# A change to a kernel

A Trainium2 kernel in raw Bass. Each change is traced through the code before it is run; then its result is given, and at the end why.

## The inputs

From the reference program:

~~~python
kernel_name = 'mk_prb_d1_jaxref_r2_11a9bf'
_drawn_inputs = setup_inputs
def setup_inputs(seed: int=0):
    np.random.seed(seed)
    _w = jnp.asarray
    def _L0_attn_setup():
        import jax, jax.numpy as jnp
        import numpy as np
        B, S, E = (2, 1024, 512)
        H, W_SIZE = (16, 128)
        D = E // H
        key = jax.random.key(seed)
        ks = jax.random.split(key, 7)
        std = 1.0 / np.sqrt(E)
        return {'x': jax.random.normal(ks[0], (B, S, E), dtype=jnp.float32), 'Wq': jax.random.normal(ks[1], (E, E), dtype=jnp.float32) * std, 'bq': jax.random.normal(ks[2], (E,), dtype=jnp.float32) * std, 'Wk': jax.random.normal(ks[3], (E, E), dtype=jnp.float32) * std, 'bk': jax.random.normal(ks[4], (E,), dtype=jnp.float32) * std, 'Wv': jax.random.normal(ks[5], (E, E), dtype=jnp.float32) * std, 'bv': jax.random.normal(ks[6], (E,), dtype=jnp.float32) * std}
    _L0_attn_in = _L0_attn_setup()
    def _L0_ffn_setup():
        import math
        import jax, jax.numpy as jnp
        import numpy as np
        CAPACITY_FACTOR = 1.25
        key = jax.random.key(seed)
        ks = jax.random.split(key, 5)
        B, S, H, F, E = (4, 2048, 512, 512, 32)
        scale_in = 1.0 / math.sqrt(H)
        scale_mid = 1.0 / math.sqrt(F)
        return {'x': jax.random.normal(ks[0], (B, S, H), dtype=jnp.float32), 'w_router': jax.random.normal(ks[1], (H, E), dtype=jnp.float32) * scale_in, 'w_gate': jax.random.normal(ks[2], (E, H, F), dtype=jnp.float32) * scale_in, 'w_up': jax.random.normal(ks[3], (E, H, F), dtype=jnp.float32) * scale_in, 'w_down': jax.random.normal(ks[4], (E, F, H), dtype=jnp.float32) * scale_mid}
    _L0_ffn_in = _L0_ffn_setup()
    _d = {'L0_attn_x': _L0_attn_in['x'], 'L0_attn_Wq': _L0_attn_in['Wq'], 'L0_attn_bq': _L0_attn_in['bq'], 'L0_attn_Wk': _L0_attn_in['Wk'], 'L0_attn_bk': _L0_attn_in['bk'], 'L0_attn_Wv': _L0_attn_in['Wv'], 'L0_attn_bv': _L0_attn_in['bv'], 'L0_ffn_w_router': _L0_ffn_in['w_router'], 'L0_ffn_w_gate': _L0_ffn_in['w_gate'], 'L0_ffn_w_up': _L0_ffn_in['w_up'], 'L0_ffn_w_down': _L0_ffn_in['w_down']}
    _x0 = _d['L0_attn_x']
    _d['L0_attn_x'] = jax.random.normal(jax.random.fold_in(jax.random.key(seed), 1), (8, 1024, 512), dtype=_x0.dtype)
    del _x0
    return _d
def setup_inputs(seed=0):
    import zlib
    import numpy as np
    out = dict(_drawn_inputs(seed))
    spreads = {}
    factors = {'L0_attn_Wq': 2.833, 'L0_attn_bq': 8.0, 'L0_attn_bk': 8.0, 'L0_attn_bv': 8.0}
    for name, (base, spread) in spreads.items():
        noise = np.random.default_rng([zlib.crc32(name.encode()), seed]).standard_normal(out[name].shape)
        drawn = base * np.exp(spread * noise) if base else spread * noise
        out[name] = jnp.asarray(drawn.astype(out[name].dtype))
    for name, factor in factors.items():
        out[name] = (out[name] * factor).astype(out[name].dtype)
    return out
~~~

## The kernel

This version passes the check below. Parts that the changes do not touch are left out, as marked.

~~~python
from contextlib import ExitStack
import numpy as np
import concourse.bass as bass
from concourse import mybir
ALU = mybir.AluOpType
ACT = mybir.ActivationFunctionType
F32 = mybir.dt.float32
F32R = mybir.dt.float32r
BF16 = mybir.dt.bfloat16
U32 = mybir.dt.uint32
I32 = mybir.dt.int32
P = 128
class Once:
    def __init__(self, engine):
        self.engine = engine
        self.passed = {}
    def wait_ge(self, sem, value):
        if value > self.passed.get(id(sem), 0):
            self.passed[id(sem)] = value
            self.engine.wait_ge(sem, value)
def build(nc, x, Wq, bq, Wk, bk, Wv, bv, w_router, w_gate, w_up, w_down, out):
    B, S, E = x.shape
    H = 16
    D = E // H
    CH = E // D
    HT = S // CH
    BAND = 128
    TOK = B * S
    NX, _, FF = w_gate.shape
    CAP = -(-5 * TOK // (4 * NX))
    SLOTS = NX * CAP
    KT = E // P
    QH = 4
    QT = QH * HT
    NQ = TOK // QT
    QB = H // QH
    NT = S // P
    NS = NQ * NT
    TT = P // CH
    TPQ = QT // P
    NTOK = TOK // P
# ... lines 42 to 48 stand in the diff
    RS = 4
    wide_of = [min(P, CAP - r * P) for r in range(NR)]
    HALF, LAST = E // 2, NR - 1
    assert wide_of[LAST] == P // 2
    SCALE = float(D) ** -0.5
    FAR = float(1 << 20)
    TERMS = ((0, 0), (0, 1), (1, 0))
    assert BAND == P and QT == 256 and TT == 8 and FF == E and E == 512
    x_rows = x.rearrange("b s e -> (b s) e")
# ... lines 58 to 64 stand in the diff
        first = max(T - 1, 0)
        return first, min(T + 2, NT) - first
    turn_list = [(s, jj) for s in range(NS) for jj in range(window(s % NT)[1])]
    turn_no = {key: n for n, key in enumerate(turn_list)}
    turned_count = {}
    moved = [0, 0]
# ... lines 71 to 84 stand in the diff
        def sb(name, shape, dt=F32, c=None):
            return (c or ctx).enter_context(nc.sbuf_tensor(name, shape, dt))
        def ps(name, shape):
            return ctx.enter_context(nc.psum_tensor(name, shape, F32))
        p_score = ps("p_score", [P, 2, 512])
        p_turn = ps("p_turn", [P, 2, 512])
        p_att = ps("p_att", [P, 512])
        p_proj = ps("p_proj", [P, 2, 512])
        p_misc = ps("p_misc", [P, 512])
        token_of = sb("token_of", [P, NR, NX], U32)
        gate_of = sb("gate_of", [P, NR, NX])
        half_row_of = sb("half_row_of", [P, NX], U32)
        which_half = sb("which_half", [P, 1])
        ident = sb("ident", [P, P])
        slot_of = sb("slot_of", [P, NTOK], U32)
        id_gate = sb("id_gate", [P, NTOK, 2])
        c1 = ctx.enter_context(ExitStack())
        def sb1(name, shape, dt=F32):
            return sb(name, shape, dt, c1)
        wt = sb1("wt", [P, 3, 2, KT, E], F32R)
        q_land = sb1("q_land", [96, CH, QT], F32R)
        ks = [sb1("ks0", [96, CH, QT], F32R)]
        stage = sb1("stage", [P, 2, KT, QT])
        bias_v = sb1("bias_v", [P, E])
        xt = sb1("xt", [P, 2, KT, QT], F32R)
        xn = sb1("xn", [P, TPQ, E])
        res = sb1("res", [P, XR, E])
        prob = sb1("prob", [P, SR, 3 * P])
        ks.append(sb1("ks1", [96, CH, QT], F32R))
        bias = sb1("bias", [P, 3, KT])
        wr = sb1("wr", [P, KT, NX])
        wr_parts = sb1("wr_parts", [P, KT, 2, NX], F32R)
        mask = sb1("mask", [P, CH, 3 * TT])
        qn = sb1("qn", [96, QT, CH], F32R)
        row_max = sb1("row_max", [P, 2, NT, QH])
        vsum = sb1("vsum", [P, 2, NT], F32R)
        far_pick = sb1("far_pick", [2 * NT, NT])
        ones2 = sb1("ones2", [P, 2])
        stats = sb1("stats", [P, TPQ, 6])
        moments = sb1("moments", [P, TPQ, 2])
        rstd = sb1("rstd", [P, TPQ])
        veps = sb1("veps", [P, TPQ])
        newton = sb1("newton", [P, TPQ])
        tri = sb1("tri", [P, P], BF16)
        ones_bf = sb1("ones_bf", [P, P], BF16)
        ex_iota = sb1("ex_iota", [P, NX])
        logitT = sb1("logitT", [2 * NX, QT])
        logit = sb1("logit", [P, TPQ, NX])
        logit_lo = sb1("logit_lo", [P, TPQ, NX])
        top = sb1("top", [P, TPQ, 8])
        top_i = sb1("top_i", [P, TPQ, 8], U32)
        top_f = sb1("top_f", [P, TPQ])
        ntop = sb1("ntop", [P, TPQ])
        expl = sb1("expl", [P, TPQ, NX])
        expsum = sb1("expsum", [P, TPQ])
        onehot = sb1("onehot", [P, 2, NX], BF16)
        seen = sb1("seen", [P, 2, NX], BF16)
        pos_junk = sb1("pos_junk", [P, TPQ, NX])
        pos = sb1("pos", [P, TPQ])
        rej = sb1("rej", [P, TPQ])
        slot_f = sb1("slot_f", [P, TPQ])
        probT = sb1("probT", [P, PR, QH * P])
        vn = sb1("vn", [P, 2, NT, P])
        attT = sb1("attT", [P, 4 * P])
        far_e = sb1("far_e", [P, 4 * P])
        neg_max = sb1("neg_max", [P, 2, NT, QH])
        e_out = sb1("e_out", [P, 2, NT, QH])
        row_sum = sb1("row_sum", [P, 2, NT, QH])
        den = sb1("den", [P, 2, NT, QH])
        rden = sb1("rden", [P, 2, NT, QH])
        n_out = sb1("n_out", [P, NT, QH])
# ... lines 156 to 162 stand in the diff
        tab_rows = q_land[0:NX, :, :].bitcast(F32).rearrange("n c t -> n (c t)")[:, 0:2 * NR * P]
        c1.close()
        xg = sb("xg", [P, 2, NR, E])
        wraw_first = sb("wraw_first", [P, RE, KT, FF])
        xe = [sb("xe0", [P, 2, KT, CAP], F32R)]
        wsplit_first = sb("wsplit_first", [P, RS - 1, 2, KT, FF], F32R)
        yb = sb("yb", [P, 2, NR, E])
        xe.append(sb("xe1", [P, 2, KT, CAP], F32R))
        wraw_rest = sb("wraw_rest", [P, RW - RE, KT, FF])
        wsplit_rest = sb("wsplit_rest", [P, 1, 2, KT, FF], F32R)
        sg = sb("sg", [P, 2, CAP])
        hid = sb("hid", [P, 2, KT, CAP])
        hparts = sb("hparts", [P, 2, KT, LAST * P], F32R)
        wraw = [wraw_first[:, i] for i in range(RE)] + [wraw_rest[:, i] for i in range(RW - RE)]
        wsplit = [wsplit_first[:, i] for i in range(RS - 1)] + [wsplit_rest[:, 0]]
        s_const, s_tab, s_bv, s_wr = sem("s_const"), sem("s_tab"), sem("s_bv"), sem("s_wr")
        s_wraw = [sem(f"s_wraw{i}") for i in range(3)]
        s_wturn, s_whi, s_wlo = sem("s_wturn"), sem("s_whi"), sem("s_wlo")
        s_pick, s_rsplit = sem("s_pick"), sem("s_rsplit")
        s_x = [sem(f"s_x{i}") for i in range(XR)]
        s_stats, s_mom, s_veps, s_seed = sem("s_stats"), sem("s_mom"), sem("s_veps"), sem("s_seed")
        s_newton, s_xn, s_resadd = sem("s_newton"), sem("s_xn"), sem("s_resadd")
        s_sum = [sem(f"s_sum{i}") for i in range(XR)]
        s_xnst = [sem(f"s_xnst{i}") for i in range(TPQ)]
        s_xturn, s_xhi, s_xlo = sem("s_xturn"), sem("s_xhi"), sem("s_xlo")
        s_proj, s_pout, s_phi, s_plo = sem("s_proj"), sem("s_pout"), sem("s_phi"), sem("s_plo")
        s_projv, s_vadd, s_vst = sem("s_projv"), sem("s_vadd"), sem("s_vst")
        s_q = [sem(f"s_q{i}") for i in range(3)]
        s_k = [[sem(f"s_k{i}{j}") for j in range(3)] for i in range(2)]
        s_v = [sem(f"s_v{i}") for i in range(2)]
        s_copy = sem("s_copy")
        s_logit, s_logT, s_logturn, s_route = sem("s_logit"), sem("s_logT"), sem("s_logturn"), sem("s_route")
        s_expl, s_place, s_scatter = sem("s_expl"), sem("s_place"), sem("s_scatter")
        s_score, s_masked, s_negm = sem("s_score"), sem("s_masked"), sem("s_negm")
        s_exp, s_eout, s_turn = sem("s_exp"), sem("s_eout"), sem("s_turn")
        s_turned = [sem("s_turned_act"), sem("s_turned_dve")]
        s_pv, s_att = sem("s_pv"), sem("s_att")
# ... lines 200 to 213 stand in the diff
        s_hhi, s_hlo, s_down, s_y = sem("s_hhi"), sem("s_hlo"), sem("s_down"), sem("s_y")
        ROUTE = 18
        R_LO, R_LOGIT, R_MAX, R_NTOP, R_IDX, R_TOPF, R_HOT, R_SEEN, R_POS, R_REJ, R_SLOTF, R_SLOT, R_GATE = (
            1, 2, 3, 5, 6, 8, 9, 11, 13, 15, 16, 17, 18)
        N_CONST = 27
        LAST_Q = NS - NT
        def xe_bank(n):
            return p_proj[:, (n + 1) % 2, :] if n < NR else p_misc[:]
        turn_banks = [p_turn[:, 0, :], p_turn[:, 1, :], p_score[:, 0, :], p_score[:, 1, :]]
        def wait_hi(w, i):
            if i < 2:
                w.wait_ge(s_first, 2 * i + 1)
            else:
                w.wait_ge(s_ehi, i - 1)
        def wait_lo(w, i):
            x_, which = divmod(i, 3)
            if i < 2:
                w.wait_ge(s_first, 2 * i + 2)
            elif which == 2:
                w.wait_ge(s_eloP, x_ + 1)
            else:
                w.wait_ge(s_eloD, 2 * (x_ - 1) + which + 1)
        def landing(q, which):
            return (q_land, s_q, 0, 1, 2) if which == 0 else (ks[q % 2], s_k[q % 2], 0, 2, 1)
        def wide(v):
            return v.unsqueeze(2).broadcast_to([P, 4 * QH, D])
        def cols(v):
            return v.rearrange("p (n d) -> p n d", d=D)
        def tg(v):
            return v.rearrange("p t g -> p (t g)")
        def pe_program(engine):
            w = Once(engine)
            e = engine
            def turn_weights(i):
                w.wait_ge(s_const, N_CONST)
                w.wait_ge(s_wraw[i], 32)
                src = raw_qkv[i].rearrange("p (t e) -> p t e", t=KT)
                for k in range(KT):
                    if i:
                        w.wait_ge(s_whi, KT * (i - 1) + k + 1)
                        w.wait_ge(s_wlo, KT * (i - 1) + k + 1)
# ... lines 255 to 447 left out
            def turn_table():
# ... lines 449 to 451 left out
                for r in range(NR):
# ... lines 453 to 456 left out
            def turn_xe(x_, r):
                wd = wide_of[r]
                n = NR * x_ + r
                w.wait_ge(s_xg[x_ % 2], 16 * NR * (x_ // 2 + 1))
                if x_ == 0:
                    w.wait_ge(s_vadd, TPQ * NQ)
                    w.wait_ge(s_token, 1)
# ... lines 464 to 474 left out
            def gate_up(x_, f):
                n = x_ * KT + f
                for which, bank, done in ((0, p_score, s_gate), (1, p_turn, s_up)):
                    i = 3 * x_ + which
                    split_done(i)
                    w.wait_ge(s_xehi, NR * (x_ + 1))
                    w.wait_ge(s_xelo, NR * (x_ + 1))
# ... lines 482 to 492 left out
            ybank = [p_proj[:, 0, :], p_proj[:, 1, :], p_att[:]]
            def down(x_):
                i = 3 * x_ + 2
                for r in range(NR):
                    wd = wide_of[r]
                    n = NR * x_ + r
                    if r == 0:
                        split_done(i)
                    if n >= 3:
                        w.wait_ge(s_y, n - 2)
                    elif n == 2:
                        w.wait_ge(s_att, 2 * NQ)
                    else:
                        w.wait_ge(s_xehi, NR)
                        w.wait_ge(s_xelo, NR)
                    if r == LAST:
                        for f in range(KT):
                            for h in range(2):
                                m = e.matmul(ybank[n % 3][h * wd:(h + 1) * wd, 0:HALF],
                                             hid[:, x_ % 2, f, r * P:r * P + wd],
                                             wraw[i % RW][:, f, h * HALF:(h + 1) * HALF],
                                             start=f == 0, stop=f == KT - 1, skip_group_check=True)
                    else:
                        for j in range(3 * KT):
# ... lines 517 to 519 left out
                            m = e.matmul(ybank[n % 3][:, :], hparts[:, a, f, r * P:(r + 1) * P],
# ... lines 521 to 558 left out
        def act_program(engine):
# ... lines 560 to 652 left out
            def attention_done():
# ... lines 654 to 667 left out
                for r in range(XR):
                    w.wait_ge(s_sum[r], 16 * (NTOK // XR))
# ... lines 670 to 685 left out
            def split_hi(i):
                w.wait_ge(s_ew[i % RW], 16 * (i // RW + 1))
                if i >= RS:
                    x_, which = divmod(i - RS, 3)
                    if which == 2:
                        w.wait_ge(s_down, NR * (x_ + 1))
# ... lines 692 to 694 left out
            def xe_hi(x_, r):
                wd = wide_of[r]
                w.wait_ge(s_xeT, NR * x_ + r + 1)
                if x_ >= 2:
                    w.wait_ge(s_up, KT * (x_ - 1))
                e.activation(xe[x_ % 2][:, 0, :, r * P:r * P + wd],
                             xe_bank(NR * x_ + r)[:, 0:KT * wd].rearrange("p (k t) -> p k t", k=KT), ACT.Copy).then_inc(s_xehi, 1)
            def silu_and_hi(x_, f):
# ... lines 703 to 708 left out
                w.wait_ge(s_down, NR * x_)
                e.activation(hparts[:, 0, f, :], hid[:, x_ % 2, f, 0:LAST * P], ACT.Copy).then_inc(s_hhi, 1)
# ... lines 711 to 745 left out
        def dve_program(engine):
            w = Once(engine)
            e = engine
            def norm_stats(tt):
                j, r = tt % TPQ, tt % XR
                w.wait_ge(s_x[r], 16 * (tt // XR + 1))
                w.wait_ge(s_xn, tt - TPQ + 1)
                e.bn_stats(stats[:, j, :], res[:, r, :]).then_inc(s_stats, 1)
                w.wait_ge(s_stats, tt + 1)
                e.bn_aggr(moments[:, j, :], stats[:, j, :]).then_inc(s_mom, 1)
            def norm_scale(q):
                w.wait_ge(s_mom, TPQ * (q + 1))
                w.wait_ge(s_newton, 12 * q)
                e.tensor_scalar(veps[:], moments[:, :, 1], 1e-5, None, ALU.add).then_inc(s_veps, 1)
                w.wait_ge(s_veps, q + 1)
                w.wait_ge(s_xn, TPQ * q)
                e.tensor_scalar(rstd[:].bitcast(I32), veps[:].bitcast(I32), -0.5, float(0x5F3759DF), ALU.mult,
                                ALU.add).then_inc(s_seed, 1)
            def layer_norm(tt):
# ... lines 765 to 770 left out
                e.tensor_scalar(xn[:, j, :], res[:, tt % XR, :], moments[:, j, 0:1], rstd[:, j:j + 1], ALU.subtract,
                                ALU.mult).then_inc(s_xn, 1)
# ... lines 773 to 789 left out
            def v_add(q, t):
# ... lines 791 to 793 left out
                e.tensor_tensor(stage_v[:, t, :], p_proj[:, t, :], bias_v[:], ALU.add).then_inc(s_vadd, 1)
            def logits(q):
# ... lines 796 to 800 left out
                e.tensor_tensor(logit[:], both[:, :, 0, :], logit_lo[:], ALU.add).then_inc(s_route, 1)
            def choose(q):
# ... lines 803 to 808 left out
                e.tensor_scalar(ntop[:], top[:, :, 0], -1.0, None, ALU.mult).then_inc(s_route, 1)
# ... lines 810 to 819 left out
            def place(q):
# ... lines 821 to 823 left out
                if q:
                    e.tensor_tensor(seen[:, new, :], seen[:, 1 - new, :], onehot[:, 0, :],
                                    ALU.add).then_inc(s_route, 1)
# ... lines 827 to 829 left out
                e.tensor_tensor(seen[:, new, :], seen[:, new, :], onehot[:, 1, :], ALU.add).then_inc(s_route, 1)
                w.wait_ge(s_place, q + 1)
                for t in range(TPQ):
                    e.tensor_tensor_reduce(pos_junk[:, t], onehot[:, t, :], p_misc[:, t * NX:(t + 1) * NX], 1.0, 0.0,
                                           ALU.mult, ALU.add, pos[:, t:t + 1]).then_inc(s_route, 1)
                w.wait_ge(s_route, base + R_POS + TPQ - 1)
                e.tensor_scalar(rej[:], pos[:], float(CAP), FAR, ALU.is_gt, ALU.mult).then_inc(s_route, 1)
                e.scalar_tensor_tensor(out=slot_f[:], in0=top_f[:], scalar=float(CAP), in1=pos[:], op0=ALU.mult,
                                       op1=ALU.add).then_inc(s_route, 1)
                w.wait_ge(s_route, base + R_SLOTF)
                e.scalar_tensor_tensor(out=slot_of[:, tiles], in0=slot_f[:], scalar=-1.0, in1=rej[:], op0=ALU.add,
                                       op1=ALU.add).then_inc(s_route, 1)
# ... lines 842 to 850 left out
            def masked(s, g):
# ... lines 852 to 861 left out
                if g == 0 and q >= 2:
                    w.wait_ge(s_norm, 8 * (q - 1))
                e.tensor_tensor_reduce(
                    prob[:, slot, 0:CH * wd].rearrange("p (t c) -> p c t", c=CH),
                    p_score[:, g % 2, 0:CH * wd].rearrange("p (c t) -> p c t", c=CH),
                    mask[:, :, m_lo:m_lo + wd], 1.0, 0.0, ALU.mult, ALU.max,
# ... lines 868 to 874 left out
            def far_weigh(s):
# ... lines 876 to 881 left out
                w.wait_ge(s_norm, 4 * h)
                e.tensor_tensor(cols(far_e[:]), cols(p_misc[:]), wide(eo), ALU.mult).then_inc(s_fare, 1)
                w.wait_ge(s_dsum, 2 * h + 2)
                e.reciprocal(tg(rden[:, par, four, :]), tg(den[:, par, four, :])).then_inc(s_den, 1)
            def far_add(s):
# ... lines 887 to 889 left out
                e.tensor_tensor(far_e[:], p_misc[:], far_e[:], ALU.add).then_inc(s_add, 1)
# ... lines 891 to 926 left out
            def table_out():
                w.wait_ge(s_tabturn, 1)
                for r in range(NR):
                    e.tensor_copy(token_of[:, r, :], p_proj[:, 0, 2 * r * NX:(2 * r + 1) * NX])
                    e.tensor_copy(gate_of[:, r, :], p_proj[:, 0, (2 * r + 1) * NX:(2 * r + 2) * NX])
                e.tensor_scalar(half_row_of[:], p_proj[:, 0, 2 * LAST * NX:(2 * LAST + 1) * NX], 2.0, which_half[:, 0:1],
                                ALU.mult, ALU.add).then_inc(s_token, 1)
            def attention_done():
                w.wait_ge(s_score, NS * QH)
                w.wait_ge(s_exp, NS * 2)
                w.wait_ge(s_turn, len(turn_list))
                w.wait_ge(s_projv, TPQ * NQ)
                w.wait_ge(s_logit, NQ)
                w.wait_ge(s_place, NQ)
                w.wait_ge(s_scatter, 16 * NTOK)
                w.wait_ge(s_vsum, NQ)
                w.wait_ge(s_vturn, NQ)
                w.wait_ge(s_copy, 4 * NQ)
                for r in range(XR):
                    w.wait_ge(s_sum[r], 16 * (NTOK // XR))
                for j in range(TPQ):
                    w.wait_ge(s_xnst[j], 16 * NQ)
                w.wait_ge(s_vst, 16 * NQ)
                w.wait_ge(s_pv, NS)
            def split_lo(i):
                x_, which = divmod(i, 3)
                if which == 2:
                    return
                wait_hi(w, i)
                e.tensor_tensor(wsplit[i % RS][:, 1], wraw[i % RW], wsplit[i % RS][:, 0].bitcast(F32),
                                ALU.subtract).then_inc(s_eloD, 1)
            def xe_lo(x_, r):
                wd = wide_of[r]
                hi = xe[x_ % 2][:, 0, :, r * P:r * P + wd]
                w.wait_ge(s_xehi, NR * x_ + r + 1)
                e.tensor_tensor(xe[x_ % 2][:, 1, :, r * P:r * P + wd],
                                xe_bank(NR * x_ + r)[:, 0:KT * wd].rearrange("p (k t) -> p k t", k=KT), hi.bitcast(F32),
                                ALU.subtract).then_inc(s_xelo, 1)
            def hidden(x_, f):
                n = x_ * KT + f
                w.wait_ge(s_silu, n + 1)
                w.wait_ge(s_up, n + 1)
                w.wait_ge(s_down, NR * (x_ - 1))
                e.tensor_tensor(hid[:, x_ % 2, f], sg[:, n % 2], p_turn[:, n % 2, 0:CAP],
                                ALU.mult).then_inc(s_hid, 1)
                w.wait_ge(s_hhi, n + 1)
                e.tensor_tensor(hparts[:, 1, f, :], hid[:, x_ % 2, f, 0:LAST * P], hparts[:, 0, f, :].bitcast(F32),
                                ALU.subtract).then_inc(s_hlo, 1)
            ybank = [p_proj[:, 0, :], p_proj[:, 1, :], p_att[:]]
            def y_out(x_):
                for r in range(NR):
# ... lines 978 to 987 stand in the diff
                norm_stats(tt)
            norm_scale(0)
            for tt in range(TPQ):
                layer_norm(tt)
            weights_lo(0)
            for tt in range(TPQ):
                x_lo(tt)
            weights_lo(1)
            weights_lo(2)
            split_router()
            for tt in range(TPQ, 2 * TPQ):
                norm_stats(tt)
            norm_scale(1)
            for tt in range(TPQ, 2 * TPQ):
                layer_norm(tt)
            for t in range(TPQ):
                v_add(0, t)
            for tt in range(TPQ, 2 * TPQ):
                x_lo(tt)
            logits(0)
            choose(0)
            place(0)
            for pair in range(2):
                masked(0, 2 * pair)
                masked(0, 2 * pair + 1)
            for s in range(LAST_Q + 2):
                step(s)
            table_out()
            for s in range(LAST_Q + 2, NS - 1):
                step(s)
            xe_lo(0, 0)
            step(NS - 1)
            xe_lo(0, 1)
            xe_lo(0, 2)
            step(NS)
            step(NS + 1)
            attention_done()
            for x_ in range(NX):
                for which in range(3):
                    i = 3 * (x_ + 1) + which
                    if which == 1:
# ... lines 1029 to 1035 left out
        def pool_program(engine):
# ... lines 1037 to 1080 left out
            def newton_steps(q):
                w.wait_ge(s_seed, q + 1)
                n = 12 * q
                for _ in range(3):
                    w.wait_ge(s_newton, n)
                    e.tensor_tensor(newton[:], rstd[:], rstd[:], ALU.mult).then_inc(s_newton, 1)
                    w.wait_ge(s_newton, n + 1)
                    e.tensor_tensor(newton[:], newton[:], veps[:], ALU.mult).then_inc(s_newton, 1)
                    w.wait_ge(s_newton, n + 2)
                    e.tensor_scalar(newton[:], newton[:], -0.5, 1.5, ALU.mult, ALU.add).then_inc(s_newton, 1)
                    w.wait_ge(s_newton, n + 3)
                    e.tensor_tensor(rstd[:], rstd[:], newton[:], ALU.mult).then_inc(s_newton, 1)
                    n += 4
            def residual(tt):
                w.wait_ge(s_xn, tt + 1)
                e.tensor_tensor(res[:, tt % XR, :], res[:, tt % XR, :], xn[:, tt % TPQ, :],
                                ALU.add).then_inc(s_resadd, 1)
            def scatter_slots(q):
                w.wait_ge(s_route, ROUTE * q + R_GATE)
                w.wait_ge(s_tab, 16)
                for tt in range(q * TPQ, (q + 1) * TPQ):
                    e.indirect_dma_start(
                        out=slot_table[:, :], out_offset=bass.IndirectOffsetOnAxis(ap=slot_of[:, tt:tt + 1], axis=0),
                        in_=id_gate[:, tt, :], in_offset=None, bounds_check=SLOTS - 1,
                        oob_is_err=False).then_inc(s_scatter, 16)
# ... lines 1106 to 1108 left out
                w.wait_ge(s_pout, n + 1)
                e.tensor_copy(hi.bitcast(F32R), lo).then_inc(s_phi, 1)
                w.wait_ge(s_phi, n + 1)
                e.tensor_tensor(lo.bitcast(F32R), lo, hi, ALU.subtract).then_inc(s_plo, 1)
            def copy_q(q, j):
                for half in range(2):
                    w.wait_ge(s_q[half], 128 * (q + 1))
                w.wait_ge(s_q[2], 16 * (q + 1))
                if q:
                    w.wait_ge(s_score, ((q - 1) * NT + 2 * j + 2) * QH)
                cut = slice(j * 2 * TT, (j + 1) * 2 * TT)
                src = q_land[:].bitcast(F32).rearrange("p c (g t) -> p g t c", g=QH)
                dst = qn[:].rearrange("p (g t) c -> p g t c", g=QH)
                e.tensor_copy(dst[:, :, cut, :], src[:, :, cut, :]).then_inc(s_copy, 1)
            def denominators(s):
                q, T = divmod(s, NT)
                h, par, t0 = s // 4, q % 2, (T // 4) * 4
                four = slice(t0, t0 + 4)
                total = tg(den[:, par, four, :])
                w.wait_ge(s_eout, s + 1)
                w.wait_ge(s_den, h)
                e.tensor_tensor(total, tg(n_out[:, four, :]), tg(e_out[:, par, four, :]),
                                ALU.mult).then_inc(s_dsum, 1)
                w.wait_ge(s_dsum, 2 * h + 1)
                e.tensor_tensor(total, total, tg(row_sum[:, par, four, :]), ALU.add).then_inc(s_dsum, 1)
            def normalize(s):
                q, T = divmod(s, NT)
                h, par, t0 = s // 4, q % 2, (T // 4) * 4
                b, qd = divmod(q, QB)
                w.wait_ge(s_add, h + 1)
                w.wait_ge(s_den, h + 1)
                if qd == 0:
                    if b:
                        for t in range(t0, t0 + 4):
                            w.wait_ge(s_store[t], 16 * b)
                    else:
                        w.wait_ge(s_whi, 3 * KT)
                        w.wait_ge(s_wlo, 3 * KT)
                for_t = ao[:, t0:t0 + 4, qd * P:(qd + 1) * P].rearrange("p t (g d) -> p t g d", d=D)
                tiles = far_e[:].rearrange("p (t g d) -> p t g d", t=4, g=QH)
                rd = rden[:, par, t0:t0 + 4, :]
# ... lines 1150 to 1163 stand in the diff
                if T in (3, 7) and q < NQ:
                    denominators(s)
                if ahead and T < 3:
                    for f in range(2 * (T % 2), 2 * (T % 2) + 2):
                        stage_split(q + 1, T // 2, f)
                if ahead and T in (3, 4):
                    stage_split(q + 1, 1, T - 1)
                if ahead and T >= 4:
                    copy_q(q + 1, T - 4)
                if T == 4 and ahead:
                    scatter_slots(q + 1)
                if q + 2 < NQ:
                    if T == 3:
                        newton_steps(q + 2)
                    if T == 7:
                        residual((q + 2) * TPQ)
                if T == 0 and 0 < q < NQ - 1:
# ... lines 1181 to 1187 stand in the diff
                if x_ >= 2:
                    w.wait_ge(s_xeT, NR * (x_ - 1))
                for r in range(NR):
                    wd = wide_of[r]
                    e.indirect_dma_start(
# ... lines 1193 to 1211 stand in the diff
                w.wait_ge(s_copy, 4 * NQ)
                for half in range(2):
                    w.wait_ge(s_k[(NQ - 1) % 2][half], 128 * (NQ // 2))
                e.tensor_copy(wsplit[i][:, 0], wraw[i]).then_inc(s_first, 1)
            def first_lo(i):
                w.wait_ge(s_first, 2 * i + 1)
                e.tensor_tensor(wsplit[i][:, 1], wraw[i], wsplit[i][:, 0].bitcast(F32),
                                ALU.subtract).then_inc(s_first, 1)
            def split_lo(i):
                x_, which = divmod(i, 3)
                if which != 2:
                    return
                wait_hi(w, i)
                e.tensor_tensor(wsplit[i % RS][:, 1], wraw[i % RW], wsplit[i % RS][:, 0].bitcast(F32),
                                ALU.subtract).then_inc(s_eloP, 1)
            def scatter_y(x_):
                for r in range(LAST):
                    w.wait_ge(s_y, NR * x_ + r + 1)
                    e.indirect_dma_start(
# ... lines 1231 to 1243 stand in the diff
            for which in range(2):
                for f in range(KT):
                    stage_split(0, which, f)
            newton_steps(1)
            for j in range(4):
                copy_q(0, j)
            for tt in range(TPQ, 2 * TPQ):
                residual(tt)
            scatter_slots(0)
            for s in range(LAST_Q + 1):
                step(s)
            first_hi(0)
            step(LAST_Q + 1)
            first_lo(0)
            step(LAST_Q + 2)
            for j in range(TPQ):
                w.wait_ge(s_xnst[j], 16 * NQ)
            gather_x(0)
            step(LAST_Q + 3)
            first_hi(1)
            step(LAST_Q + 4)
            first_lo(1)
            step(LAST_Q + 5)
            gather_x(1)
# ... lines 1268 to 1283 stand in the diff
            w = Once(engine)
            e = engine
            def load_x(tt):
                r = tt % XR
                if tt >= XR:
                    w.wait_ge(s_sum[r], 16 * (tt // XR))
                e.dma_start(res[:, r, :], x_rows[tt * P:(tt + 1) * P, :]).then_inc(s_x[r], 16)
# ... lines 1291 to 1297 stand in the diff
                dst, landed, hi_row, lo_row, _ = landing(q, which)
                w.wait_ge(s_plo, 2 * KT * q + KT * which + 2 * half + 2)
                if which == 0:
                    w.wait_ge(s_copy, 4 * q)
                elif q >= 2:
                    w.wait_ge(s_score, (q - 1) * NT * QH)
                for part, row in ((0, hi_row), (1, lo_row)):
                    for c4 in range(4):
                        e.dma_start(
                            dst[row * D:(row + 1) * D, 8 * half + c4:8 * half + c4 + 5:4, :].bitcast(F32),
                            stage[c4 * D:(c4 + 1) * D, part, 2 * half:2 * half + 2, :],
                        ).then_inc(landed[half], 16)
            def double(q, which):
                dst, landed, hi_row, _, again = landing(q, which)
                n = q + 1 if which == 0 else q // 2 + 1
                for half in range(2):
                    w.wait_ge(landed[half], 128 * n)
                e.dma_start(dst[again * D:(again + 1) * D, :, :].bitcast(F32),
                            dst[hi_row * D:(hi_row + 1) * D, :, :].bitcast(F32)).then_inc(landed[2], 16)
            def store_v(q):
                w.wait_ge(s_vadd, TPQ * (q + 1))
                e.dma_start(v_rows[q * QT:(q + 1) * QT, :].rearrange("(t p) e -> p t e", p=P),
                            stage_v[:]).then_inc(s_vst, 16)
            def fetch_v(q):
                w.wait_ge(s_vst, 16 * (q + 1))
                if q >= 2:
                    w.wait_ge(s_pv, (q - 1) * NT)
                    w.wait_ge(s_vsum, q - 1)
                heads = v_rows[q * QT:(q + 1) * QT, :].rearrange("(g t) (c d) -> g (t c) d", g=QH, d=D)
# ... lines 1327 to 1347 stand in the diff
                if ahead:
                    if T == 2:
                        double(q + 1, 0)
                    if T == 6:
                        double(q + 1, 1)
                    if T == 7:
                        fetch_v(q + 1)
                if ahead:
                    if T < 3:
                        move(q + 1, T // 2, T % 2)
                    if T == 4:
                        move(q + 1, 1, 1)
                    if T == 6:
                        store_v(q + 1)
                if T == 7 and q + 2 < NQ:
                    norm_out((q + 2) * TPQ)
                if T == 0 and 0 < q < NQ - 1:
                    norm_out((q + 1) * TPQ + 1)
# ... lines 1366 to 1373 stand in the diff
                    before, kind = divmod(i - RW, 3)
                    wait_hi(w, i - RW)
                    wait_lo(w, i - RW)
                    if kind == 2:
                        w.wait_ge(s_down, NR * (before + 1))
                src = (w_gate, w_up, w_down)[which]
                e.dma_start(wraw[i % RW], src[x_].rearrange("(k p) f -> p k f", p=P)).then_inc(s_ew[i % RW], 16)
            for tt in range(TPQ):
                load_x(tt)
            for i, (wm, bm) in enumerate(((Wq, bq), (Wk, bk), (Wv, bv))):
                e.dma_start(raw_qkv[i].rearrange("p (t e) -> p t e", t=KT),
                            wm.rearrange("(t p) e -> p t e", p=P)).then_inc(s_wraw[i], 16)
                e.dma_start(bias[:, i, :], bm.rearrange("(t p) -> p t", p=P),
                            allow_slow_non_contiguous=True).then_inc(s_wraw[i], 16)
            e.dma_start(bias_v[:], bv.unsqueeze(0).broadcast_to([P, E])).then_inc(s_bv, 16)
            e.dma_start(wr[:], w_router.rearrange("(k p) n -> p k n", p=P)).then_inc(s_wr, 16)
            w.wait_ge(s_const, N_CONST)
            e.dma_start(slot_table.rearrange("(p n) two -> p (n two)", p=P),
                        prob[:, 0, 0:2 * SLOTS // P]).then_inc(s_tab, 16)
            for tt in range(TPQ):
                norm_out(tt)
                load_x(tt + TPQ)
            for half in range(2):
                move(0, 0, half)
            double(0, 0)
            for half in range(2):
                move(0, 1, half)
            double(0, 1)
            store_v(0)
            w.wait_ge(s_wlo, KT)
            fetch_v(0)
            for tt in range(TPQ, 2 * TPQ):
                norm_out(tt)
                load_x(tt + TPQ)
            for s in range(NS - 1):
                step(s)
                if s == LAST_Q - 1:
                    w.wait_ge(s_projv, TPQ * NQ)
                    for i in range(2):
                        load_w(i)
                if s == LAST_Q:
# ... lines 1415 to 1418 left out
                    e.dma_start(tab_rows[:, 2 * CAP:2 * NR * P], slots[:, 2 * LAST * P:2 * CAP]).then_inc(s_tabin, 16)
# ... lines 1420 to 1427 left out
            for s in range(NS + 1, LAST_STEP):
# ... lines 1429 to 1431 left out
            for p2 in range(2):
                w.wait_ge(s_ys[p2], 16 * NR * (NX // 2))
            for t in range(NT):
                w.wait_ge(s_store[t], 16 * B)
# ... lines 1436 to 1453 left out
def kernel(**inputs):
# ... lines 1455 to 1458 left out
    for name in _INS:
        a = np.ascontiguousarray(inputs[name])
        arrays[f"in_{name}"] = a
        args.append(nc.dram_tensor(f"in_{name}", a.shape, mybir.dt.from_np(a.dtype), kind="ExternalInput").ap())
    shape = inputs["L0_attn_x"].shape
    out = nc.dram_tensor("out_x", shape, F32, kind="ExternalOutput").ap()
# ... lines 1465 to 1467 left out
~~~

## The check

Each version is built for the chip and then run in the instruction-level simulator with its race detector on. The run must end, and the outputs must be finite and agree with the reference within bounds. A version can fail by a data race, a semaphore race, a deadlock, NaN or inf, wrong values, a read of memory that it has not written, or a refusal by the build. The simulator fills memory that was never written with NaN and refuses most reads of bytes that still belong to an earlier tile.

## Change 1, to the kernel above

~~~diff
--- before.py
+++ after.py
@@ -42,7 +42,6 @@
     XR = 2
     PR = 8
     SR = 8
-    LR = 3
     NR = -(-CAP // P)
     RW = 6
     RE = 4
@@ -58,7 +57,6 @@
     out_rows = out.rearrange("b s e -> (b s) e")
     out_half_rows = out.rearrange("b s (h e) -> (b s h) e", h=2)
     xn_rows = nc.dram_tensor("xn_rows", [TOK, E], F32, kind="Internal").ap()
-    sum_rows = nc.dram_tensor("sum_rows", [TOK, E], F32, kind="Internal").ap()
     v_rows = nc.dram_tensor("v_rows", [TOK, E], F32, kind="Internal").ap()
     slot_table = nc.dram_tensor("slot_table", [SLOTS, 2], F32, kind="Internal").ap()
     def window(T):
@@ -71,14 +69,13 @@
     for s_, jj_ in turn_list:
         moved[jj_ == 1] += 1
         turned_count[s_, jj_] = moved[jj_ == 1]
-    late_add_at, late_load_at = {}, {}
+    add_rows_at = {}
     for b_ in range(B):
         for t_ in range(NT):
-            after = (6, 7, 8, 9, 10, 11, 14, 15)[t_] if b_ < B - 1 else 6 + t_
-            late_add_at[(b_ * QB + QB - 1) * NT + after] = b_ * NT + t_
-    for step_, tt_ in late_add_at.items():
-        late_load_at[step_ - 2] = tt_
-    LAST_STEP = max(late_add_at) + 2
+            after = (6, 7, 8, 9, 10, 11, 14, 15)[t_] if b_ < B - 1 else 9
+            add_rows_at.setdefault((b_ * QB + QB - 1) * NT + (min(after, 6) if t_ < 4 and b_ == B - 1 else after),
+                                   []).append(b_ * NT + t_)
+    LAST_STEP = max(add_rows_at) + 1
     with ExitStack() as ctx:
         def sem(name):
             return ctx.enter_context(nc.semaphore(name))
@@ -156,7 +153,6 @@
         far_rows = sb1("far_rows", [2 * NT, 2, P], F32R)
         far_pick_r = sb1("far_pick_r", [2 * NT, NT], F32R)
         ao = sb1("ao", [P, NT, E])
-        late = sb1("late", [P, LR, E])
         stage_v = sb1("stage_v", [P, TPQ, E])
         raw_qkv = [vn[:].rearrange("p a t c -> p (a t c)"), ao[:, 0:4, :].rearrange("p t e -> p (t e)"),
                    ao[:, 4:8, :].rearrange("p t e -> p (t e)")]
@@ -200,14 +196,11 @@
         s_vsum, s_vsplit, s_vturn, s_frow = sem("s_vsum"), sem("s_vsplit"), sem("s_vturn"), sem("s_frow")
         s_far, s_fare, s_dsum, s_den, s_fin, s_add, s_norm = (sem(n) for n in (
             "s_far", "s_fare", "s_dsum", "s_den", "s_fin", "s_add", "s_norm"))
-        s_late = [sem(f"s_late{i}") for i in range(LR)]
-        s_resdone = sem("s_resdone")
         s_store = [sem(f"s_store{i}") for i in range(NT)]
         s_tabin, s_tabturn, s_token = sem("s_tabin"), sem("s_tabturn"), sem("s_token")
         s_ew = [sem(f"s_ew{i}") for i in range(RW)]
         s_first, s_ehi, s_eloD, s_eloP = sem("s_first"), sem("s_ehi"), sem("s_elo_dve"), sem("s_elo_pool")
         s_xg = [sem(f"s_xg{i}") for i in range(2)]
-        s_yb = [sem(f"s_yb{i}") for i in range(2)]
         s_ys = [sem(f"s_ys{i}") for i in range(2)]
         s_xeT, s_xehi, s_xelo = sem("s_xe_turn"), sem("s_xe_hi"), sem("s_xe_lo")
         s_gate, s_up, s_silu, s_hid = sem("s_gate"), sem("s_up"), sem("s_silu"), sem("s_hid")
@@ -978,10 +971,9 @@
                     n = NR * x_ + r
                     part = slice(0, HALF if r == LAST else E)
                     w.wait_ge(s_down, n + 1)
-                    w.wait_ge(s_yb[x_ % 2], 16 * NR * (x_ // 2 + 1))
-                    e.scalar_tensor_tensor(out=yb[:, x_ % 2, r, part], in0=ybank[n % 3][:, part],
-                                           scalar=gate_of[:, r, x_:x_ + 1], in1=yb[:, x_ % 2, r, part],
-                                           op0=ALU.mult, op1=ALU.add).then_inc(s_y, 1)
+                    w.wait_ge(s_ys[x_ % 2], 16 * NR * (x_ // 2))
+                    e.tensor_scalar(yb[:, x_ % 2, r, part], ybank[n % 3][:, part], gate_of[:, r, x_:x_ + 1], None,
+                                    ALU.mult).then_inc(s_y, 1)
             w.wait_ge(s_const, N_CONST)
             e.tensor_copy(far_pick_r[:], far_pick[:]).then_inc(s_pick, 1)
             for tt in range(TPQ):
@@ -1150,14 +1142,13 @@
                 for t in range(4):
                     e.tensor_tensor(for_t[:, t], tiles[:, t], rd[:, t].unsqueeze(2).broadcast_to([P, QH, D]),
                                     ALU.mult).then_inc(s_norm, 1)
-            def late_add(s):
-                if s not in late_add_at:
-                    return
-                tt = late_add_at[s]
-                r, t = tt % LR, tt % NT
-                w.wait_ge(s_late[r], 16 * (tt // LR + 1))
-                w.wait_ge(s_norm, 8 * (tt // NT) * QB + 8 * (QB - 1) + (4 if t < 4 else 8))
-                e.tensor_tensor(ao[:, t, :], ao[:, t, :], late[:, r, :], ALU.add).then_inc(s_resdone, 1)
+            def add_rows(s):
+                for tt in add_rows_at.get(s, ()):
+                    t = tt % NT
+                    w.wait_ge(s_sum[tt % XR], 16 * (tt // XR + 1))
+                    w.wait_ge(s_norm, 8 * (tt // NT) * QB + 8 * (QB - 1) + (4 if t < 4 else 8))
+                    e.dma_start(out_rows[tt * P:(tt + 1) * P, :], ao[:, t, :],
+                                accum_op=ALU.add).then_inc(s_store[t], 16)
             def step(s):
                 q, T = divmod(s, NT)
                 ahead = q + 1 < NQ
@@ -1181,7 +1172,7 @@
                     residual((q + 1) * TPQ + 1)
                 if T == 1 and 0 < q <= NQ or T == 5 and q < NQ:
                     normalize(s - 2)
-                late_add(s)
+                add_rows(s)
             def gather_x(x_):
                 w.wait_ge(s_token, 1)
                 w.wait_ge(s_projv, TPQ * NQ)
@@ -1193,19 +1184,6 @@
                         out=xg[0:wd, x_ % 2, r, :], out_offset=None, in_=xn_rows[:, :],
                         in_offset=bass.IndirectOffsetOnAxis(ap=token_of[0:wd, r, x_:x_ + 1], axis=0),
                         bounds_check=TOK - 1, oob_is_err=False).then_inc(s_xg[x_ % 2], 16)
-            def gather_base(x_):
-                w.wait_ge(s_token, 1)
-                if x_ >= 2:
-                    w.wait_ge(s_ys[x_ % 2], 16 * NR * (x_ // 2))
-                for r in range(LAST):
-                    e.indirect_dma_start(
-                        out=yb[:, x_ % 2, r, :], out_offset=None, in_=out_rows[:, :],
-                        in_offset=bass.IndirectOffsetOnAxis(ap=token_of[:, r, x_:x_ + 1], axis=0),
-                        bounds_check=TOK - 1, oob_is_err=False).then_inc(s_yb[x_ % 2], 16)
-                e.indirect_dma_start(
-                    out=yb[:, x_ % 2, LAST, 0:HALF], out_offset=None, in_=out_half_rows[:, :],
-                    in_offset=bass.IndirectOffsetOnAxis(ap=half_row_of[:, x_:x_ + 1], axis=0),
-                    bounds_check=2 * TOK - 1, oob_is_err=False).then_inc(s_yb[x_ % 2], 16)
             def first_hi(i):
                 w.wait_ge(s_ew[i], 16)
                 w.wait_ge(s_score, LAST_Q * QH)
@@ -1231,13 +1209,13 @@
                         out=out_rows[:, :],
                         out_offset=bass.IndirectOffsetOnAxis(ap=token_of[:, r, x_:x_ + 1], axis=0),
                         in_=yb[:, x_ % 2, r, :], in_offset=None, bounds_check=TOK - 1,
-                        oob_is_err=False).then_inc(s_ys[x_ % 2], 16)
+                        oob_is_err=False, compute_op=ALU.add).then_inc(s_ys[x_ % 2], 16)
                 w.wait_ge(s_y, NR * (x_ + 1))
                 e.indirect_dma_start(
                     out=out_half_rows[:, :],
                     out_offset=bass.IndirectOffsetOnAxis(ap=half_row_of[:, x_:x_ + 1], axis=0),
                     in_=yb[:, x_ % 2, LAST, 0:HALF], in_offset=None, bounds_check=2 * TOK - 1,
-                    oob_is_err=False).then_inc(s_ys[x_ % 2], 16)
+                    oob_is_err=False, compute_op=ALU.add).then_inc(s_ys[x_ % 2], 16)
             newton_steps(0)
             for tt in range(TPQ):
                 residual(tt)
@@ -1268,16 +1246,15 @@
             for s in range(LAST_Q + 6, NS + 1):
                 step(s)
             split_lo(2)
+            gather_x(2)
             for s in range(NS + 1, LAST_STEP):
                 step(s)
             for t in range(NT):
                 w.wait_ge(s_store[t], 16 * B)
-            gather_base(0)
             for x_ in range(NX):
-                if x_ + 2 < NX:
+                if x_ and x_ + 2 < NX:
                     gather_x(x_ + 2)
                 if x_ + 1 < NX:
-                    gather_base(x_ + 1)
                     split_lo(3 * x_ + 5)
                 scatter_y(x_)
         def sp_program(engine):
@@ -1291,7 +1268,7 @@
             def norm_out(tt):
                 j, r = tt % TPQ, tt % XR
                 w.wait_ge(s_resadd, tt + 1)
-                e.dma_start(sum_rows[tt * P:(tt + 1) * P, :], res[:, r, :]).then_inc(s_sum[r], 16)
+                e.dma_start(out_rows[tt * P:(tt + 1) * P, :], res[:, r, :]).then_inc(s_sum[r], 16)
                 w.wait_ge(s_xn, tt + 1)
                 e.dma_start(xn_rows[tt * P:(tt + 1) * P, :], xn[:, j, :]).then_inc(s_xnst[j], 16)
             def move(q, which, half):
@@ -1327,21 +1304,6 @@
                 for g in range(QH):
                     e.dma_start(vn[:, q % 2, :, g * D:(g + 1) * D],
                                 heads[g].rearrange("(n p) d -> p n d", p=P)).then_inc(s_v[q % 2], 16)
-            def late_load(s):
-                if s not in late_load_at:
-                    return
-                tt = late_load_at[s]
-                r = tt % LR
-                w.wait_ge(s_sum[tt % XR], 16 * (tt // XR + 1))
-                w.wait_ge(s_resdone, tt - LR + 1)
-                e.dma_start(late[:, r, :], sum_rows[tt * P:(tt + 1) * P, :]).then_inc(s_late[r], 16)
-            def late_store(s):
-                if s not in late_add_at:
-                    return
-                tt = late_add_at[s]
-                t = tt % NT
-                w.wait_ge(s_resdone, tt + 1)
-                e.dma_start(out_rows[tt * P:(tt + 1) * P, :], ao[:, t, :]).then_inc(s_store[t], 16)
             def step(s):
                 q, T = divmod(s, NT)
                 ahead = q + 1 < NQ
@@ -1366,8 +1328,6 @@
                 if T == 0 and 0 < q < NQ - 2:
                     for tt in range((q + 2) * TPQ, (q + 3) * TPQ):
                         load_x(tt)
-                late_store(s - 1)
-                late_load(s)
             def load_w(i):
                 x_, which = divmod(i, 3)
                 if i >= RW:
~~~

### Trace

1. Hunks, in order.
   - `LR` and `sum_rows` go.
   - `late_add_at`/`late_load_at` become `add_rows_at`, with lists of tiles per step; `LAST_STEP` shrinks.
   - `late` [P,3,E] goes; `stage_v` follows `ao` directly.
   - `s_late`, `s_resdone`, `s_yb` go.
   - `y_out` becomes a plain `tensor_scalar` into `yb`, waiting on `s_ys`.
   - Pool `late_add` becomes `add_rows`, a DMA with `accum_op=ALU.add` from `ao` to `out_rows`, incrementing `s_store[t]`.
   - `gather_base` goes; both scatters get `compute_op=ALU.add`.
   - `gather_x(2)` moves ahead of step 257.
   - `norm_out` writes `out_rows`; SP `late_load`/`late_store` go.

2. Constants: TOK=8192, NX=32, CAP=320, NR=3, widths 128/128/64, NQ=32, QB=4, NT=8, NS=256, TPQ=2, NTOK=64, B=8.

3. `add_rows_at`. For b=0 the base is 24, so tiles 0..7 fall at steps 30,31,32,33,34,35,38,39. For b=7 the base is 248: t<4 gives min(9,6)=6, step 254; t>=4 gives step 257. Max is 257, so `LAST_STEP`=258. Pool's `range(NS + 1, LAST_STEP)` runs step 257, which holds `normalize(255)` (T=1, q=32) and then `add_rows(257)`. All 64 tiles are issued. SP's step 257 has no remaining work in the printed body; the lines of its last loop are left out.

4. Are the attention rows final when added? `normalize(s - 2)` runs at T=5 for tiles 0..3 and at T=1 of the next q for tiles 4..7, each with four `s_norm` increments. For b=0, t=0 the wait is 8*3+4=28: three full q and the first half of q=3, reached in step 29, before step 30. For t=4 it is 32, reached in step 33, before step 34. For b=7, t=4: 224+24+8=256, reached at `normalize(255)` in step 257, ahead of `add_rows(s)`. The wait is on completion counts, so the unordered Q7 cores do not matter.

5. Can the add meet the base write of the same row? `norm_out(tt)` writes the row and increments `s_sum[r]`; `add_rows` waits `16 * (tt // XR + 1)`. Could a later store fill the count? `load_x(tt+2)` waits for `s_sum[r]` before refilling `res`, and `norm_out(tt+2)` needs that load, so increments on one semaphore are serial. The Trainium skill's DMA page warns that an accumulate reads its destination and writes later with nothing holding the bytes; here each row has one earlier writer, fully waited for. Adds in flight together touch different rows.

6. Does that wait block Pool? For b=7, tiles 62 and 63 are stored by SP at q=29 T=7 and q=30 T=0, steps 239 and 240, far before 254. For b=0, tile 7 is stored before step 39. No cycle.

7. Reuse of `ao`. `normalize` with qd==0 waits `s_store[t]` for 16*b. For b=1, t0=0 runs at step 37 and needs tiles 0..3, issued at 30..33. t0=4 runs at step 41 and needs tiles 4..7, issued at 34,35,38,39. Both are issued earlier on the same queue. That wait also orders successive increments of one `s_store[t]`.

8. Removed waits around `yb`. Formerly Pool wrote `yb` after every store, and DVE followed via `s_yb`. Now DVE writes it first. Which stage 1 bytes lie there? From the start of c1: `wt` 0–49152, `q_land` to 65536, `ks0` to 81920, `stage` to 90112, `bias_v` to 92160, `xt` to 100352, `xn` to 104448, `res` to 108544, `prob` to 120832. Stage 2: `xg` 12288, `wraw_first` to 45056, `xe0` to 55296, `wsplit_first` to 104448, `yb` 104448–116736. So `yb` covers `res` and most of `prob`. DVE's `attention_done` waits all `s_sum` (and every `s_sum` follows its `s_resadd`), `s_turn` at len(turn_list), and `s_exp` at NS*2. Those cover the DMA and Pool readers of `res` and the visible handoffs of `prob`. It stands before the expert loop, so the alias is covered.

9. Does dropping `late` shift an alias? It lies behind `ao`, at about 207800. Stage 2 ends with `hparts` near 180800, short of `ao`. Only `stage_v` moves, 6144 bytes down, and space shrinks.

10. Slot reuse of `yb`. Each expert makes 2+1 scatters of 16, thus 48. `y_out(2)` waits `s_ys[0]` 48, `y_out(0)` and `y_out(1)` wait 0, `y_out(31)` waits 720, and SP's end wait is 768. The scatters of expert 2 need `s_y` from `y_out(2)`, so they cannot fill the earlier count. The r=LAST write is 0:256 on all partitions, matching both `down` halves (2x64) and the scatter's source. A PSUM input, an SBUF output and a [P,1] scalar are legal on VectorE.

11. Ordering of the scatters. Pool waits every `s_store[t]` at 128 before `scatter_y(0)`, so base and attention adds have landed. Are indices repeated? `top_f` gives each token one expert, and `slot_of` is expert*CAP+pos-1, with rejected tokens pushed by FAR. Filled slots hold distinct tokens, and half rows 2*token+half are distinct.

12. Empty slots: about 256 of 320 are filled on average. Their id comes from the fill in `prob[:, 0, ...]`, whose writer is left out. An id beyond TOK-1 is skipped by `bounds_check`; an in-range id would repeat, and the DMA page says a repeated accumulate row keeps one addend. The earlier version already gathered and rewrote rows without order between experts, which a repeated real token would have spoiled, so an out-of-range fill is likely, though not shown.

13. `gather_x(2)` early: it waits `s_xeT` at 3. PE waits `s_xg[0]` at 48 before those turns, so the new increments cannot meet that wait, and `xg[:, 0]` has been read. Could Pool stall here while PE needs `normalize(255)`? DVE runs `xe_lo(0, 2)`, needing those three turns, before `step(NS)` and `step(NS + 1)`. `far_weigh` for h=63 needs `s_norm` 252, from `normalize(251)` at step 253. Nothing printed makes the turns depend on step 257. The loop's `if x_ and ...` prevents a second issue; experts 3..31 follow.

14. Legality: the DMA page gives per-element accumulate to SWDGE only, and both forms are issued on `gpsimd`, fp32 to fp32, into HBM. The indirect accumulate-add scatter is a form it names. The Trainium skill does not say how the builder spells the arguments. No printed line names a removed buffer or semaphore.

15. Weighing: order of addition stays (x+xn)+attention, then gate*y, so values hold. The riskiest new access is the accumulate onto the row stored by `norm_out`, closed by `w.wait_ge(s_sum[tt % XR], 16 * (tt // XR + 1))`; next is DVE's early write of `yb`, closed by `attention_done`. The remaining doubt is the unseen fill and builder details. The forecast is a pass.

Verdict before the run: it passes the check (chance of passing: 86 in 100).

### Result

The version passed the check.

## Why change 1 passed

A near version failed with a data race:

~~~text
RaceCondition: Single-core race (core 0)
READ(xg) without proper synchronization with prior op WRITE(xg) that updates s_xg0 to 112, but this READ only waited on s_xg0 >= 96. The prior op is SDMA packets on SWDGE queue 0 (qPoolDynamic) engines 0,1,2,3,4,5,6,7,8,9,10,11,12,13,14,15 (#137 on engine 0).
Prior Instruction I-37833 :  PL DMACopy out=[dt.float32@xg_set:[[3072, 128], [1, 512]]] in=[dt.float32@xn_rows_set:[[512, 8192], [1, 512]], dt.uint32@token_of_set+2:[[96, 128], [1, 1]], R[Pool_val_8191_37831]] queue=qPoolDynamic mode=Copy oob_is_err=False cce_op=AluOpType.bypass single_packet=False ant_dge_precooked=False  update:S[s_xg0]+=16
[cut]
~~~

From that version to this one:

~~~diff
--- before.py
+++ after.py
@@ -1253,5 +1253,5 @@
                 w.wait_ge(s_store[t], 16 * B)
             for x_ in range(NX):
-                if x_ + 2 < NX:
+                if x_ and x_ + 2 < NX:
                     gather_x(x_ + 2)
                 if x_ + 1 < NX:
~~~

The easiest place to break is the early `gather_x(2)`, added before Pool's step 257. It refills `xg[:, 0]`, and besides `s_token` and `s_projv` its only wait, the one that guards the readers of the old rows, is `w.wait_ge(s_xeT, NR * (x_ - 1))`, which is 3. The loop's `if x_ and x_ + 2 < NX:` keeps it the only gather of expert 2.

The counts follow from the code. Each gather makes three DMAs of 16. Expert 0 takes `s_xg[0]` to 48 and expert 2 to 96. `turn_xe` waits `16 * NR * (x_ // 2 + 1)`, which is 96 for expert 2.

In the near version the loop at `x_` = 0 called `gather_x(2)` again. Its wait on `s_xeT` at 3 does not protect expert 2's reads. Its first DMA takes the semaphore from 96 to 112 and writes `xg` while a reader has waited only for 96. That matches the message's "updates s_xg0 to 112" and ">= 96". The reader is likely PE's turn of expert 2, since the message does not print the reading instruction.

By the code, the duplicate would also bring the count to 144, expert 4's threshold, before expert 4's rows arrive (not run). That the gather into `xg` here waits for the readers of the old rows comes from the code; the message shows a read that had not waited for a prior write.

The DRAM accumulates hold through the waits on `s_sum` and, before the scatters, on `s_store` at 128.

On a chip. No chip run of this version is shown, and a pass in the simulator leaves that open.

The trace in hindsight. The forecast was right. Step 13 decided it: it followed the early `gather_x(2)` through `s_xeT` at 3 and `s_xg[0]` at 48, and named the guard against a second issue. Steps 5 and 11 close the accumulates, and steps 8 and 10 the reuse of `yb`. Recounted: 28, 32 and 256 for `s_norm`; 104448 to 116736 for `yb`; 720 and 768 for `s_ys`. 

Step 12 rested on a left-out fill and a guess. The result shows that the fill did no detected harm with these inputs, but does not print its value. Step 14's doubt about the builder accepting `accum_op` and `compute_op` is settled. Step 13's lack of a stall is confirmed for the simulator only.

To carry over. When a prefetch is hoisted out of a loop, check that the loop skips exactly that issue, and recount the semaphore: a duplicate both overwrites the slot during its reads and advances the count towards a later wait.
